# A change to a kernel

A Trainium2 kernel in raw Bass. Each change is traced through the code before it is run; then its result is given, and at the end why.

## The inputs

The reference program's inputs, by name, type and shape:

~~~text
x: float32 [32, 128, 32, 32]
L0_conv_gamma: float32 [128]
L0_conv_beta: float32 [128]
L0_conv_w_in: float32 [256, 128]
L0_conv_b_in: float32 [256]
L0_conv_w_ih: float32 [512, 256]
L0_conv_b_ih: float32 [512]
L0_conv_w_hh: float32 [512, 512]
L0_conv_b_hh: float32 [512]
L0_conv_w_out: float32 [128, 512]
L0_conv_b_out: float32 [128]
L1_attn_Wq: float32 [128, 128]
L1_attn_bq: float32 [128]
L1_attn_Wk: float32 [128, 128]
L1_attn_bk: float32 [128]
L1_attn_Wv: float32 [128, 128]
L1_attn_bv: float32 [128]
L1_attn_Wo: float32 [128, 128]
L1_attn_bo: float32 [128]
L1_attn_Ws: float32 [128, 1]
L1_attn_bs: float32 [1]
L1_ffn_gate_w: float32 [64, 128]
L1_ffn_gate_b: float32 [64]
L1_ffn_weight1: float32 [64, 129, 512]
L1_ffn_weight2: float32 [64, 513, 128]
~~~

## The kernel

This version passes the check below. Parts that the changes do not touch are left out, as marked.

~~~python
from contextlib import ExitStack
import concourse.bass as bass
from concourse import mybir
from concourse.alu_op_type import AluOpType as ALU
F32 = mybir.dt.float32
F16 = mybir.dt.float16
I32 = mybir.dt.int32
ACT = mybir.ActivationFunctionType
AX_X = mybir.AxisListType.X
B, C, L = 32, 128, 1024
GROUPS = 32
RIN, RH = 256, 512
KI, KH = RIN // 128, RH // 128
T = 8
NBLK = L // T
E, H, TOPK = 64, 512, 8
KE = H // 128
Q = 128
NQ = L // Q
WINDOW, STRIDE, FIRST = 128, 64, 4
NG = FIRST + L // STRIDE - 1
W_TOP = 2.0 ** 14
H_SCALE = 2.0 ** 12
NEG = -1.0e30
DECAY = 0.9048374180359595
SCALE = 1.0 / C ** 0.5
ACT_ID = ACT.Identity
class Chain:
    def __init__(self, eng, sem, base=0):
        self.eng, self.sem, self.base, self.n = eng, sem, base, 0
    def step(self, ins):
        self.n += 1
        ins.then_inc(self.sem, 1)
        self.eng.wait_ge(self.sem, self.base + self.n)
class Store:
    def __init__(self, nc, ctx):
        self.nc, self.ctx = nc, ctx
    def sb(self, name, shape, dt=F32):
        t = self.ctx.enter_context(self.nc.sbuf_tensor(name, shape, dt))
        return t
    def ps(self, name, shape, dt=F32):
        return self.ctx.enter_context(self.nc.psum_tensor(name, shape, dt))
    def sem(self, name):
        return self.ctx.enter_context(self.nc.semaphore(name))
def load_and_norm(nc, d, x_sb, scale_cb, shift_cb):
    NLOAD = 8
    PER = B // NLOAD
    with ExitStack() as ctx:
        st = Store(nc, ctx)
# ... lines 50 to 74 left out
        with nc.Block() as block:
            @block.sync
            def _(sp):
                sp.dma_start(group_mean[:], d["c_group_mean"]).then_inc(params_loaded, 16)
                sp.dma_start(gamma[:], d["L0_conv_gamma"]).then_inc(params_loaded, 16)
                sp.dma_start(beta[:], d["L0_conv_beta"]).then_inc(params_loaded, 16)
                for i in range(NLOAD):
                    sp.dma_start(x_sb[:, i * PER:(i + 1) * PER, :],
                                 xd[i * PER:(i + 1) * PER].rearrange("b c l -> c b l")).then_inc(x_loaded[i], 16)
            @block.tensor
            def _(pe):
                pe.wait_ge(params_loaded, 48)
                pe.wait_ge(moments_ready, 2)
                nc.tensor.matmul(ps_gn[:].rearrange("p a b -> p (a b)"), group_mean[:],
                                 moments[:].rearrange("p a b -> p (a b)")).then_inc(group_ready, 1)
            @block.gpsimd
            def _(pool):
                nc.gpsimd.memset(half_neg[:], -0.5).then_inc(pow_ready, 1)
                pool.wait_ge(pow_ready, 1)
                pool.wait_ge(var_ready, 1)
                nc.gpsimd.tensor_tensor(gr[:], t2[:], half_neg[:], ALU.pow).then_inc(rstd_ready, 1)
                pool.wait_ge(var_ready, 2)
                nc.gpsimd.tensor_tensor(bn[:, 3:4], bn[:, 2:3], half_neg[:, 0:1], ALU.pow).then_inc(rstd_ready, 1)
            @block.vector
            def _(dve):
# ... lines 100 to 131 left out
                ch.step(v.tensor_reduce(bn[:, 4:5], e2[:], AX_X, ALU.add))
                v.tensor_scalar(bn[:, 2:3], bn[:, 4:5], 1.0 / B, 1e-5, ALU.mult, ALU.add).then_inc(var_ready, 1)
                dve.wait_ge(rstd_ready, 2)
                dve.wait_ge(params_loaded, 48)
# ... lines 136 to 140 left out
def rnn_layer(nc, d, x_sb, scale_cb, shift_cb, ln_r, ln_mr, spikes):
    with ExitStack() as ctx:
        st = Store(nc, ctx)
        w_in = st.sb("w_in", [C, RIN])
        w_ih = st.sb("w_ih", [128, KI, RH])
        xg_all = st.sb("xg_all", [128, 2, T, KH, B])
        w_hh = xg_all[:].rearrange("p a t k b -> p (a t k b)").rearrange("p (k m) -> p k m", k=KH)
        w_out = st.sb("w_out", [128, KH, C])
        b_in = st.sb("b_in", [128, KI])
        b_ih = st.sb("b_ih", [128, KH])
        b_hh = st.sb("b_hh", [128, KH])
        b_g = st.sb("b_g", [128, KH])
        b_out = st.sb("b_out", [C, 1])
        stat_w = st.sb("stat_w", [C, 2, 32])
        ws = st.sb("ws", [C, 1])
        bs = st.sb("bs", [B, 1])
        mean_w = st.sb("mean_w", [C, C])
        w_abs = st.sb("w_abs", [128, 4])
        w_scale = st.sb("w_scale", [128, 2])
        w_hi = st.sb("w_hi", [128, KH, RH], F16)
        w_lo = st.sb("w_lo", [128, KH, RH], F16)
        h_hi = [st.sb(f"h_hi{p}", [128, KH, T, B], F16) for p in range(2)]
        h_lo = [st.sb(f"h_lo{p}", [128, KH, T, B], F16) for p in range(2)]
        h = [st.sb(f"h{p}", [128, KH, T, B]) for p in range(2)]
        xg = [xg_all[:, p] for p in range(2)]
        pre = [[st.sb(f"pre{s}{i}", [128, 2, B]) for i in range(2)] for s in "ab"]
        xn = st.sb("xn", [C, T, B])
        xn_s = st.sb("xn_s", [C, T, B])
        tz = st.sb("tz", [128, KI, T * B])
        inp = st.sb("inp", [128, KI, T * B])
        y = [st.sb(f"y{p}", [C, T, B]) for p in range(2)]
        ysq = st.sb("ysq", [C, T, B])
        rows = st.sb("rows", [96, B, T])
        sm = st.sb("sm", [B, 3, T])
# ... lines 175 to 180 left out
        ps_h = [[st.ps(f"ps_h{s}{i}", [128, 512]) for i in range(2)] for s in "ab"]
        ps_xg = [st.ps(f"ps_xg{i}", [128, 2, T * B]) for i in range(2)]
        ps_z = st.ps("ps_z", [128, KI, T * B])
        ps_y = st.ps("ps_y", [128, 512])
        loaded = st.sem("rnn_loaded")
        setup = st.sem("rnn_setup")
        mean_ready = st.sem("mean_ready")
        psum_ready = [st.sem(f"psum_ready_{s}") for s in "ab"]
        pre_ready = [st.sem(f"pre_ready_{s}") for s in "ab"]
        h_ready = [st.sem(f"h_ready_{s}") for s in "ab"]
        hi_ready = [st.sem(f"hi_ready_{s}") for s in "ab"]
        lo_ready = [st.sem(f"lo_ready_{s}") for s in "ab"]
        w_step = st.sem("w_step")
        w_max = st.sem("w_max")
# ... lines 195 to 199 left out
        tz_ready = st.sem("tz_ready")
        inp_ready = st.sem("inp_ready")
        xgp_ready = st.sem("xgp_ready")
        xg_ready = st.sem("xg_ready")
        yp_ready = st.sem("yp_ready")
        y_ready = st.sem("y_ready")
        ysq_ready = st.sem("ysq_ready")
        y_stored = st.sem("y_stored")
        stp_ready = st.sem("stp_ready")
# ... lines 209 to 212 left out
        lif_step = st.sem("lif_step")
        spk_ready = st.sem("spk_ready")
        NLOADS = 11
        SETUP = 8
        def tokens(g):
            return x_sb[:, :, bass.ds(g * T, T)].rearrange("c b l -> c l b")
        with nc.Block() as block:
            @block.sync
            def _(sp):
                for dst, name in ((w_in, "L0_conv_w_in"), (w_ih, "L0_conv_w_ih"),
                                  (w_out, "L0_conv_w_out"), (b_in, "L0_conv_b_in"), (b_ih, "L0_conv_b_ih"),
                                  (b_hh, "L0_conv_b_hh"), (b_out, "L0_conv_b_out"), (ws, "L1_attn_Ws"),
                                  (mean_w, "c_mean")):
                    sp.dma_start(dst[:], d[name]).then_inc(loaded, 16)
                sp.dma_start(w_hh, d["L0_conv_w_hh"]).then_inc(loaded, 16)
                sp.dma_start(bs[:], d["L1_attn_bs"].partition_broadcast(B)).then_inc(loaded, 16)
                def move(g):
                    sp.wait_ge(rows_ready, g + 1)
                    if not isinstance(g, int) or g > 0:
# ... lines 232 to 236 left out
                with sp.Fori(1, NBLK) as g:
                    move(g)
                sp.wait_ge(rows_moved, 48 * NBLK)
            def pe_inproj(pe, g):
                pe.wait_ge(xn_ready, g + 1)
                if not isinstance(g, int) or g > 0:
                    pe.wait_ge(inp_ready, g)
                for m in range(KI):
                    last = nc.tensor.matmul(ps_z[:, m, :], w_in[:, m * 128:(m + 1) * 128],
                                            xn[:].rearrange("c t b -> c (t b)"), start=(m == 0), stop=True,
                                            skip_group_check=True)
                last.then_inc(z_ready, 1)
            def pe_xgate(pe, g, m):
                if m == 0:
                    pe.wait_ge(inp_ready, g + 1)
                if m % 2 == 0 and (not isinstance(g, int) or g > 0):
                    pe.wait_ge(xg_ready, 2 * g - 1 + m // 2)
# ... lines 254 to 257 left out
                if m % 2 == 1:
                    last.then_inc(xgp_ready, 1)
            def pe_yproj(pe, g, p, half):
                if half == 0 and (not isinstance(g, int) or g > 0):
                    pe.wait_ge(rows_ready, g)
                pe.wait_ge(h_ready[half], (g + 1) * T)
                for k in (0, 1) if half == 0 else (2, 3):
                    last = nc.tensor.matmul(ps_y[:, 0:T * B], w_out[:, k, :],
                                            h[p][:, k].rearrange("q t b -> q (t b)"), start=(k == 0),
                                            stop=(k == KH - 1), skip_group_check=True)
                if half == 1:
                    last.then_inc(yp_ready, 1)
            def pe_stats(pe, g, p):
                pe.wait_ge(y_ready, g + 1)
                for i in range(2):
                    nc.tensor.matmul(ps_y[32 * i:32 * i + 32, 0:T * B], stat_w[:, i, :],
                                     y[p][:].rearrange("c t b -> c (t b)"), start=True, stop=True)
                pe.wait_ge(ysq_ready, g + 1)
                nc.tensor.matmul(ps_y[64:96, 0:T * B], stat_w[:, 0, :], ysq[:].rearrange("c t b -> c (t b)"),
                                 start=True, stop=True).then_inc(stp_ready, 1)
            def pe_block(pe, g, p, ahead1=True, ahead2=True, behind=True):
                for s in range(T):
                    i = s % 2
                    q, r = (p, s - 1) if s else (1 - p, T - 1)
                    def mm(half, ks, w, hx, first=False, last=False):
                        for k in ks:
                            for m in (2 * half, 2 * half + 1):
                                ins = nc.tensor.matmul(ps_h[half][i][:, (m % 2) * B:(m % 2 + 1) * B],
                                                       w[:, k, m * 128:(m + 1) * 128], hx[q][:, k, r, :],
                                                       start=(first and k == 0 and m % 2 == 0), stop=last,
                                                       skip_group_check=True)
                        if last:
                            ins.then_inc(psum_ready[half], 1)
                    pe.wait_ge(hi_ready[0], g * T + s + 1)
                    for half in range(2):
                        mm(half, (0, 1), w_hi, h_hi, first=True)
                        mm(half, (0, 1), w_lo, h_hi)
                    pe.wait_ge(lo_ready[0], g * T + s + 1)
                    for half in range(2):
                        mm(half, (0, 1), w_hi, h_lo)
                    pe.wait_ge(hi_ready[1], g * T + s + 1)
                    mm(0, (2, 3), w_hi, h_hi)
                    mm(0, (2, 3), w_lo, h_hi)
                    pe.wait_ge(lo_ready[1], g * T + s + 1)
                    mm(0, (2, 3), w_hi, h_lo, last=True)
                    mm(1, (2, 3), w_hi, h_hi)
                    mm(1, (2, 3), w_lo, h_hi)
                    mm(1, (2, 3), w_hi, h_lo, last=True)
                    if s < 4 and ahead1:
                        pe_xgate(pe, g + 1, s)
                    if s in (4, 5) and behind:
                        pe_yproj(pe, g - 1, 1 - p, s - 4)
                    if s == 6 and ahead2:
                        pe_inproj(pe, g + 2)
                    if s == 7 and behind:
                        pe_stats(pe, g - 1, 1 - p)
            def act_z(act, g):
                act.wait_ge(z_ready, g + 1)
                if not isinstance(g, int) or g > 0:
                    act.wait_ge(inp_ready, g)
                for m in range(KI):
                    last = nc.scalar.activation(tz[:, m, :], ps_z[:, m, :], ACT.Tanh, bias=b_in[:, m:m + 1])
                last.then_inc(tz_ready, 1)
            def act_xg(act, g, p, half):
                act.wait_ge(xgp_ready, 2 * g + half + 1)
                for m in (2 * half, 2 * half + 1):
                    last = nc.scalar.activation(xg[p][:, :, m, :],
                                                ps_xg[half][:, m % 2, :].rearrange("q (t b) -> q t b", b=B),
                                                ACT_ID, bias=b_g[:, m:m + 1])
                last.then_inc(xg_ready, 1)
            def act_rows(act, g):
                act.wait_ge(stp_ready, g + 1)
                if not isinstance(g, int) or g > 0:
                    act.wait_ge(rows_moved, 48 * g)
                nc.scalar.copy(rows[:].rearrange("q b t -> q t b"),
                               ps_y[0:96, 0:T * B].rearrange("q (t b) -> q t b", b=B)).then_inc(rows_ready, 1)
            def act_block(act, g, p, ahead1=True, ahead2=True, behind2=True):
                for s in range(T):
                    for half in range(2):
                        act.wait_ge(pre_ready[half], g * T + s + 1)
                        nc.scalar.activation(h[p][:, 2 * half:2 * half + 2, s, :], pre[half][s % 2][:], ACT.Tanh
                                             ).then_inc(h_ready[half], 1)
                    if s == 0 and behind2:
                        act_rows(act, g - 2)
                    if s in (1, 3) and ahead1:
                        act_xg(act, g + 1, 1 - p, s // 2)
                    if s == 6 and ahead2:
                        act_z(act, g + 2)
            def dve_inp(dve, g):
                dve.wait_ge(tz_ready, g + 1)
                if not isinstance(g, int) or g > 0:
                    dve.wait_ge(xgp_ready, 2 * g)
                for m in range(KI):
                    last = nc.vector.scalar_tensor_tensor(inp[:, m, :], ps_z[:, m, :], b_in[:, m:m + 1],
                                                          tz[:, m, :], ALU.add, ALU.subtract)
                last.then_inc(inp_ready, 1)
            def dve_y(dve, g, p, free=True):
                dve.wait_ge(yp_ready, g + 1)
                if free:
                    dve.wait_ge(y_stored, g - 1)
                nc.vector.scalar_tensor_tensor(y[p][:], ps_y[:, 0:T * B].rearrange("c (t b) -> c t b", b=B),
                                               b_out[:, 0:1], tokens(g), ALU.add, ALU.add).then_inc(y_ready, 1)
            def dve_var(dve, g):
                dve.wait_ge(rows_moved, 48 * g + 48)
                ch = Chain(dve, var_step, g * 2)
                ch.step(nc.vector.tensor_tensor(ln_t[:, 0, :], sm[:, 0, :], sm[:, 0, :], ALU.mult))
                ch.step(nc.vector.tensor_tensor(ln_t[:, 1, :], sm[:, 2, :], ln_t[:, 0, :], ALU.subtract))
                nc.vector.tensor_scalar(ln_t[:, 2, :], ln_t[:, 1, :], 0.0, 1e-5, ALU.max, ALU.add
                                        ).then_inc(sm_ready, 1)
            def dve_lif(dve, g, p, s):
                if s == 0:
                    dve.wait_ge(cur_ready, g + 1)
# ... lines 370 to 375 left out
                    nc.vector.tensor_scalar(spikes[:, bass.ds(g * T, T)], memp[:], 1.0, None, ALU.is_ge
                                            ).then_inc(spk_ready, 1)
                    dve.wait_ge(spk_ready, g + 1)
            def dve_block(dve, g, p, ahead2=True, behind=True, behind2=True, behind3=True):
                dve.wait_ge(xg_ready, 2 * g + 2)
                for s in range(T):
                    for half in range(2):
                        dve.wait_ge(psum_ready[half], g * T + s + 1)
                        nc.vector.scalar_tensor_tensor(
                            pre[half][s % 2][:].rearrange("q m b -> q (m b)"), ps_h[half][s % 2][:, 0:2 * B],
                            w_scale[:, 1:2], xg[p][:, s, 2 * half:2 * half + 2, :].rearrange("q m b -> q (m b)"),
                            ALU.mult, ALU.add).then_inc(pre_ready[half], 1)
                    for half in range(2):
                        ks = slice(2 * half, 2 * half + 2)
                        dve.wait_ge(h_ready[half], g * T + s + 1)
                        nc.vector.tensor_scalar(h_hi[p][:, ks, s, :], h[p][:, ks, s, :], H_SCALE, None, ALU.mult
                                                ).then_inc(hi_ready[half], 1)
                        dve.wait_ge(hi_ready[half], g * T + s + 2)
                        nc.vector.scalar_tensor_tensor(h_lo[p][:, ks, s, :], h[p][:, ks, s, :], H_SCALE,
                                                       h_hi[p][:, ks, s, :], ALU.mult, ALU.subtract
                                                       ).then_inc(lo_ready[half], 1)
                    if s == 4 and behind2:
                        dve_var(dve, g - 2)
                    if s == 5 and behind:
                        dve_y(dve, g - 1, 1 - p, behind3)
                    if behind3:
                        dve_lif(dve, g - 3, 1 - p, s)
                    if s == 7 and ahead2:
                        dve_inp(dve, g + 2)
            def pool_xn(pool, g):
                if not isinstance(g, int) or g > 0:
                    pool.wait_ge(z_ready, g)
                nc.gpsimd.tensor_tensor(xn_s[:], tokens(g), scale_cb[:].unsqueeze(1).to_broadcast([C, T, B]),
                                        ALU.mult).then_inc(xn_step, 1)
                pool.wait_ge(xn_step, g + 1)
                nc.gpsimd.tensor_tensor(xn[:], xn_s[:], shift_cb[:].unsqueeze(1).to_broadcast([C, T, B]),
                                        ALU.add).then_inc(xn_ready, 1)
            def pool_y(pool, g, p):
                pool.wait_ge(y_ready, g + 1)
                if not isinstance(g, int) or g > 0:
                    pool.wait_ge(stp_ready, g)
                nc.gpsimd.tensor_tensor(ysq[:], y[p][:], y[p][:], ALU.mult).then_inc(ysq_ready, 1)
                nc.gpsimd.tensor_copy(tokens(g), y[p][:]).then_inc(y_stored, 1)
            def pool_ln(pool, g, p, free=True):
                pool.wait_ge(sm_ready, g + 1)
                mean, dot = sm[:, 0, :], sm[:, 1, :]
# ... lines 422 to 428 left out
                    pool.wait_ge(spk_ready, g - 1)
                nc.gpsimd.tensor_tensor(cur[p][:], ln_t[:, 4, :], bs[:, 0:1].to_broadcast([B, T]), ALU.add
                                        ).then_inc(cur_ready, 1)
            def pool_block(pool, g, p, ahead2=True, behind=True, behind2=True, behind3=True):
                if behind2:
                    pool_ln(pool, g - 2, p, behind3)
                if ahead2:
                    pool_xn(pool, g + 2)
                if behind:
                    pool_y(pool, g - 1, 1 - p)
            FRONT, TAIL = 4, 2
            def run(eng, one):
                for g in range(FRONT):
                    one(eng, g, g % 2)
                with eng.Fori(0, (NBLK - FRONT - TAIL) // 2) as it:
                    for q in range(2):
                        one(eng, it * 2 + (FRONT + q), q)
                for g in range(NBLK - TAIL, NBLK):
                    one(eng, g, g % 2)
            def near(g, lo=0, hi=NBLK):
                return not isinstance(g, int) or lo <= g < hi
            @block.tensor
            def _(pe):
                pe.wait_ge(loaded, 16 * NLOADS)
                nc.tensor.matmul(ps_y[:, 0:1], mean_w[:], ws[:]).then_inc(mean_ready, 1)
                pe.wait_ge(setup, SETUP)
                pe_inproj(pe, 0)
                for m in range(KH):
                    pe_xgate(pe, 0, m)
                pe_inproj(pe, 1)
                run(pe, lambda e, g, p: pe_block(e, g, p, near(g + 1), near(g + 2), near(g - 1)))
                pe_yproj(pe, NBLK - 1, 1, 0)
                pe_yproj(pe, NBLK - 1, 1, 1)
                pe_stats(pe, NBLK - 1, 1)
            @block.scalar
            def _(act):
                act.wait_ge(loaded, 16 * NLOADS)
                act.wait_ge(setup, SETUP)
                act_z(act, 0)
                act_xg(act, 0, 0, 0)
                act_xg(act, 0, 0, 1)
                act_z(act, 1)
                run(act, lambda e, g, p: act_block(e, g, p, near(g + 1), near(g + 2), near(g - 2)))
                act_rows(act, NBLK - 2)
                act_rows(act, NBLK - 1)
            @block.vector
            def _(dve):
                v = nc.vector
                dve.wait_ge(loaded, 16 * NLOADS)
                v.tensor_reduce(w_abs[:, 0:1], w_hh.rearrange("p k m -> p (k m)"), AX_X, ALU.max,
                                apply_absolute_value=True).then_inc(w_max, 1)
                v.memset(mem[:], 0.0).then_inc(setup, 1)
                v.memset(half_neg[:], -0.5).then_inc(setup, 1)
                v.memset(one8[:], 1.0).then_inc(setup, 1)
                v.tensor_tensor(b_g[:], b_ih[:], b_hh[:], ALU.add).then_inc(setup, 1)
                for half in range(2):
                    ks = slice(2 * half, 2 * half + 2)
                    v.memset(h_hi[1][:, ks, T - 1, :], 0.0).then_inc(hi_ready[half], 1)
                    v.memset(h_lo[1][:, ks, T - 1, :], 0.0).then_inc(lo_ready[half], 1)
                dve.wait_ge(w_max, 2)
                ch = Chain(dve, w_step)
                ch.step(v.tensor_scalar(w_abs[:, 2:3], w_abs[:, 1:2], 1e-30, None, ALU.max))
                ch.step(v.tensor_scalar(w_abs[:, 3:4].bitcast(I32), w_abs[:, 2:3].bitcast(I32), 0x7F800000, None,
                                        ALU.bitwise_and))
                ch.step(v.reciprocal(w_abs[:, 2:3], w_abs[:, 3:4]))
                ch.step(v.tensor_scalar(w_scale[:, 0:1], w_abs[:, 2:3], W_TOP, None, ALU.mult))
                v.tensor_scalar(w_scale[:, 1:2], w_abs[:, 3:4], 1.0 / (W_TOP * H_SCALE), None, ALU.mult
                                ).then_inc(setup, 1)
                ch.step(v.tensor_scalar(w_hi[:], w_hh, w_scale[:, 0:1], None, ALU.mult))
                v.scalar_tensor_tensor(w_lo[:], w_hh, w_scale[:, 0:1], w_hi[:], ALU.mult, ALU.subtract
                                       ).then_inc(setup, 1)
                dve.wait_ge(mean_ready, 1)
                ch.step(v.tensor_tensor(w_abs[:, 2:3], ws[:], ps_y[:, 0:1], ALU.subtract))
                v.memset(stat_w[:, 0, :], 1.0 / C).then_inc(setup, 1)
                v.tensor_copy(stat_w[:, 1, :], w_abs[:, 2:3].to_broadcast([C, 32])).then_inc(setup, 1)
                dve.wait_ge(setup, SETUP)
                dve_inp(dve, 0)
                dve_inp(dve, 1)
                run(dve, lambda e, g, p: dve_block(e, g, p, near(g + 2), near(g - 1), near(g - 2), near(g - 3)))
                dve_y(dve, NBLK - 1, 1)
                dve_var(dve, NBLK - 2)
                for s in range(T):
                    dve_lif(dve, NBLK - 3, 1, s)
                dve_var(dve, NBLK - 1)
                for g in (NBLK - 2, NBLK - 1):
                    for s in range(T):
                        dve_lif(dve, g, g % 2, s)
            @block.gpsimd
            def _(pool):
                pool.wait_ge(w_max, 1)
                nc.gpsimd.partition_all_reduce(w_abs[:, 1:2], w_abs[:, 0:1], 128, bass.bass_isa.ReduceOp.max
                                               ).then_inc(w_max, 1)
                pool.wait_ge(setup, SETUP)
                pool.wait_ge(loaded, 16 * NLOADS)
                pool_xn(pool, 0)
                pool_xn(pool, 1)
                run(pool, lambda e, g, p: pool_block(e, g, p, near(g + 2), near(g - 1), near(g - 2), near(g - 3)))
                pool_ln(pool, NBLK - 2, 0)
                pool_y(pool, NBLK - 1, 1)
                pool_ln(pool, NBLK - 1, 1)
def after(g, n=1):
    return not isinstance(g, int) or g >= n
def apart(eng, sem):
    eng.sem_inc(sem, 1)
# ... lines 533 to 542 left out
        st = Store(nc, ctx)
# ... lines 544 to 553 left out
        loaded = st.sem("mask_loaded")
        ready = st.sem("mask_inputs_ready")
        counted = st.sem("counted")
        step = st.sem("mask_step")
# ... lines 558 to 560 left out
            def _(sp):
                for dst, name in ((tri, "c_tri"), (wv_t, "L1_attn_Wv"), (wo, "L1_attn_Wo"), (bv, "L1_attn_bv")):
                    sp.dma_start(dst[:], d[name]).then_inc(loaded, 16)
                sp.dma_start(d["s_ln"][0], ln_r[:]).then_inc(saved, 16)
                sp.dma_start(d["s_ln"][1], ln_mr[:]).then_inc(saved, 16)
                sp.wait_ge(saved, 32)
            @block.tensor
            def _(pe):
                pe.wait_ge(ready, 1)
                for h in range(2):
                    last = nc.tensor.matmul(ps_n[:, h, :], ones[:], spikes[:, h * 512:(h + 1) * 512])
                last.then_inc(counted, 1)
                pe.wait_ge(loaded, 64)
                nc.tensor.matmul(ps_w[:, 0, 0:C], wv_t[:], wo[:])
                pe.wait_ge(ready, 2)
                nc.tensor.matmul(ps_w[:, 1, 0:C], bv_cols[:], wo[:]).then_inc(counted, 1)
# ... lines 577 to 599 left out
def attention(nc, d, x_sb, mask, wvo, bvo):
    NK = 2 * Q + NG
    LAG_T, LAG_V = 2, 3
    with ExitStack() as ctx:
        st = Store(nc, ctx)
# ... lines 605 to 622 left out
        loaded = st.sem("attn_loaded")
# ... lines 624 to 877 left out
def route(nc, d, x_sb, pooled):
    NP = B // 2
    GONE = -3.0e38
    with ExitStack() as ctx:
        st = Store(nc, ctx)
# ... lines 883 to 905 left out
        loaded = st.sem("route_loaded")
# ... lines 907 to 1136 left out
def experts(nc, d, pooled):
    G = 4
    NGRP = E // G
    with ExitStack() as ctx:
        st = Store(nc, ctx)
# ... lines 1142 to 1154 left out
        loaded = st.sem("experts_loaded")
# ... lines 1156 to 1220 left out
            def _(pool):
                def one(g, half, p):
                    if after(g, 2):
                        pool.wait_ge(h_done, g - 1)
                    apart(pool, waits_apart)
                    nc.gpsimd.tensor_copy(xe[p][:], pooled[:, bass.ds(g * G, G), :]).then_inc(xe_ready, 1)
                pipelined(pool, NGRP, 2, 0, one)
# ... lines 1228 to 1255 left out
def combine(nc, d, x_sb, out):
    NP = B // 2
    with ExitStack() as ctx:
        st = Store(nc, ctx)
# ... lines 1260 to 1268 left out
            def _(act):
                def one(j, half, jp):
                    if after(j, 2):
                        act.wait_ge(mm_done, 4 * j - 4)
                    act.dma_start(wn[jp][:], d["s_wn"][bass.ds(j, 1)].rearrange("j e l -> (j e) l")
                                  ).then_inc(in_loaded[jp], 16)
                    act.dma_start(oe[jp][:], d["s_oe"][bass.ds(j * 2, 2)].rearrange("b e o -> (b e) o")
                                  ).then_inc(in_loaded[jp], 16)
                pipelined(act, NP, 2, 0, one)
# ... lines 1278 to 1290 left out
            def _(dve):
                def one(j, half, jp):
                    for q in range(2):
                        for h in range(2):
                            k = 2 * q + h
                            dve.wait_ge(mm_done, 4 * j + k + 1)
                            xs = x_sb[:, bass.ds(j * 2 + q, 1), h * 512:(h + 1) * 512].rearrange("c b l -> c (b l)")
                            nc.vector.tensor_tensor(xs, ps[4 * jp + k][:], xs, ALU.add).then_inc(added, 1)
                pipelined(dve, NP, 2, 0, one)
            @block.sync
            def _(sp):
                with sp.Fori(0, B) as b:
                    sp.wait_ge(added, b * 2 + 2)
                    sp.dma_start(out[bass.ds(b, 1)].rearrange("b c l -> c (b l)"),
                                 x_sb[:, bass.ds(b, 1), :].rearrange("c b l -> c (b l)")).then_inc(stored, 16)
                sp.wait_ge(stored, 16 * B)
def build(nc, d, out):
    with ExitStack() as ctx:
        st = Store(nc, ctx)
# ... lines 1310 to 1330 left out
def kernel(**inputs):
# ... lines 1332 to 1337 left out
    ch = np.arange(C)
# ... lines 1339 to 1373 left out
    for name, v in a.items():
        arrays["in_" + name] = np.ascontiguousarray(v)
        d[name] = nc.dram_tensor("in_" + name, v.shape, F32, kind="ExternalInput").ap()
    out = nc.dram_tensor("out_y", (B, C, L), F32, kind="ExternalOutput").ap()
    d["s_ln"] = nc.dram_tensor("s_ln", (2, B, L), F32, kind="Internal").ap()
    d["s_wn"] = nc.dram_tensor("s_wn", (B // 2, 2 * E, L), F32, kind="Internal").ap()
    d["s_oe"] = nc.dram_tensor("s_oe", (B, E, C), F32, kind="Internal").ap()
# ... lines 1381 to 1384 left out
~~~

## The check

Each version is built for the chip and then run in the instruction-level simulator with its race detector on. The run must end, and the outputs must be finite and agree with the reference within bounds. A version can fail by a data race, a semaphore race, a deadlock, NaN or inf, wrong values, a read of memory that it has not written, or a refusal by the build. The simulator fills memory that was never written with NaN and refuses most reads of bytes that still belong to an earlier tile. The race detector takes semaphore waits and drains, with what follows from them, as order. Queue order serves between TensorE's matmuls and transposes, except in the row-tile case below; on another engine it does not order a compute instruction's write after an earlier compute instruction's read, whatever the distance. It also counts as data races, when nothing orders them, two engines on one PSUM bank and 32-partition quadrant, reads included; two matmuls from different row tiles of one tiling mode into one bank and quadrant; and two Pool instructions in which different Q7 cores both read or both write the same 16 partitions, the cores being counted from each operand's start partition. A wait on an engine's compute instruction covers its earlier compute instructions. Most reads of SBUF or PSUM bytes last written under another tensor's name are refused, padding included.

## Change 1, to the kernel above

~~~diff
--- before.py
+++ after.py
@@ -20,7 +20,7 @@
 WINDOW, STRIDE, FIRST = 128, 64, 4
 NG = FIRST + L // STRIDE - 1
 W_TOP = 2.0 ** 14
-H_SCALE = 2.0 ** 12
+LO_SCALE = 2.0 ** 12
 NEG = -1.0e30
 DECAY = 0.9048374180359595
 SCALE = 1.0 / C ** 0.5
@@ -145,7 +145,6 @@
         w_ih = st.sb("w_ih", [128, KI, RH])
         xg_all = st.sb("xg_all", [128, 2, T, KH, B])
         w_hh = xg_all[:].rearrange("p a t k b -> p (a t k b)").rearrange("p (k m) -> p k m", k=KH)
-        w_out = st.sb("w_out", [128, KH, C])
         b_in = st.sb("b_in", [128, KI])
         b_ih = st.sb("b_ih", [128, KH])
         b_hh = st.sb("b_hh", [128, KH])
@@ -155,20 +154,28 @@
         ws = st.sb("ws", [C, 1])
         bs = st.sb("bs", [B, 1])
         mean_w = st.sb("mean_w", [C, C])
-        w_abs = st.sb("w_abs", [128, 4])
-        w_scale = st.sb("w_scale", [128, 2])
+        w_abs = st.sb("w_abs", [128, 4, 2])
+        w_scale = st.sb("w_scale", [128, 2, 2])
         w_hi = st.sb("w_hi", [128, KH, RH], F16)
         w_lo = st.sb("w_lo", [128, KH, RH], F16)
+        w_hi_s = st.sb("w_hi_s", [128, KH, RH], F16)
+        o_hi = st.sb("o_hi", [128, KH, C], F16)
+        o_lo = st.sb("o_lo", [128, KH, C], F16)
+        o_hi_s = st.sb("o_hi_s", [128, KH, C], F16)
+        ws_c = st.sb("ws_c", [C, 1])
         h_hi = [st.sb(f"h_hi{p}", [128, KH, T, B], F16) for p in range(2)]
         h_lo = [st.sb(f"h_lo{p}", [128, KH, T, B], F16) for p in range(2)]
-        h = [st.sb(f"h{p}", [128, KH, T, B]) for p in range(2)]
+        h = [st.sb(f"h_{s}", [128, 2, B]) for s in "ab"]
+        hi4 = [st.sb(f"hi4_{s}", [128, 2, B], F16) for s in "ab"]
         xg = [xg_all[:, p] for p in range(2)]
         pre = [[st.sb(f"pre{s}{i}", [128, 2, B]) for i in range(2)] for s in "ab"]
         xn = st.sb("xn", [C, T, B])
         xn_s = st.sb("xn_s", [C, T, B])
         tz = st.sb("tz", [128, KI, T * B])
+        w_out = tz[:].rearrange("p k n -> p (k n)").rearrange("p (k m) -> p k m", k=KH)
         inp = st.sb("inp", [128, KI, T * B])
-        y = [st.sb(f"y{p}", [C, T, B]) for p in range(2)]
+        yb = st.sb("yb", [C, T, B])
+        y = st.sb("y", [C, T, B])
         ysq = st.sb("ysq", [C, T, B])
         rows = st.sb("rows", [96, B, T])
         sm = st.sb("sm", [B, 3, T])
@@ -187,8 +194,9 @@
         mean_ready = st.sem("mean_ready")
         psum_ready = [st.sem(f"psum_ready_{s}") for s in "ab"]
         pre_ready = [st.sem(f"pre_ready_{s}") for s in "ab"]
+        hi_ready = [st.sem(f"hi_ready_{s}") for s in "ab"]
         h_ready = [st.sem(f"h_ready_{s}") for s in "ab"]
-        hi_ready = [st.sem(f"hi_ready_{s}") for s in "ab"]
+        hi4_ready = [st.sem(f"hi4_ready_{s}") for s in "ab"]
         lo_ready = [st.sem(f"lo_ready_{s}") for s in "ab"]
         w_step = st.sem("w_step")
         w_max = st.sem("w_max")
@@ -202,6 +210,7 @@
         xgp_ready = st.sem("xgp_ready")
         xg_ready = st.sem("xg_ready")
         yp_ready = st.sem("yp_ready")
+        yb_ready = st.sem("yb_ready")
         y_ready = st.sem("y_ready")
         ysq_ready = st.sem("ysq_ready")
         y_stored = st.sem("y_stored")
@@ -213,18 +222,19 @@
         lif_step = st.sem("lif_step")
         spk_ready = st.sem("spk_ready")
         NLOADS = 11
-        SETUP = 8
+        SETUP = 12
         def tokens(g):
             return x_sb[:, :, bass.ds(g * T, T)].rearrange("c b l -> c l b")
         with nc.Block() as block:
             @block.sync
             def _(sp):
                 for dst, name in ((w_in, "L0_conv_w_in"), (w_ih, "L0_conv_w_ih"),
-                                  (w_out, "L0_conv_w_out"), (b_in, "L0_conv_b_in"), (b_ih, "L0_conv_b_ih"),
+                                  (b_in, "L0_conv_b_in"), (b_ih, "L0_conv_b_ih"),
                                   (b_hh, "L0_conv_b_hh"), (b_out, "L0_conv_b_out"), (ws, "L1_attn_Ws"),
                                   (mean_w, "c_mean")):
                     sp.dma_start(dst[:], d[name]).then_inc(loaded, 16)
                 sp.dma_start(w_hh, d["L0_conv_w_hh"]).then_inc(loaded, 16)
+                sp.dma_start(w_out, d["L0_conv_w_out"]).then_inc(loaded, 16)
                 sp.dma_start(bs[:], d["L1_attn_bs"].partition_broadcast(B)).then_inc(loaded, 16)
                 def move(g):
                     sp.wait_ge(rows_ready, g + 1)
@@ -258,20 +268,21 @@
                 if m % 2 == 1:
                     last.then_inc(xgp_ready, 1)
             def pe_yproj(pe, g, p, half):
-                if half == 0 and (not isinstance(g, int) or g > 0):
+                if half == 0 and after(g):
                     pe.wait_ge(rows_ready, g)
-                pe.wait_ge(h_ready[half], (g + 1) * T)
-                for k in (0, 1) if half == 0 else (2, 3):
-                    last = nc.tensor.matmul(ps_y[:, 0:T * B], w_out[:, k, :],
-                                            h[p][:, k].rearrange("q t b -> q (t b)"), start=(k == 0),
-                                            stop=(k == KH - 1), skip_group_check=True)
+                for k in (2 * half, 2 * half + 1):
+                    for n, (w, hx) in enumerate(((o_hi, h_hi), (o_lo, h_hi), (o_hi_s, h_lo))):
+                        last = nc.tensor.matmul(ps_y[:, 0:T * B], w[:, k, :],
+                                                hx[p][:, k].rearrange("q t b -> q (t b)"),
+                                                start=(k == 0 and n == 0), stop=(k == KH - 1 and n == 2),
+                                                skip_group_check=True)
                 if half == 1:
                     last.then_inc(yp_ready, 1)
-            def pe_stats(pe, g, p):
+            def pe_stats(pe, g):
                 pe.wait_ge(y_ready, g + 1)
                 for i in range(2):
                     nc.tensor.matmul(ps_y[32 * i:32 * i + 32, 0:T * B], stat_w[:, i, :],
-                                     y[p][:].rearrange("c t b -> c (t b)"), start=True, stop=True)
+                                     y[:].rearrange("c t b -> c (t b)"), start=True, stop=True)
                 pe.wait_ge(ysq_ready, g + 1)
                 nc.tensor.matmul(ps_y[64:96, 0:T * B], stat_w[:, 0, :], ysq[:].rearrange("c t b -> c (t b)"),
                                  start=True, stop=True).then_inc(stp_ready, 1)
@@ -288,29 +299,30 @@
                                                        skip_group_check=True)
                         if last:
                             ins.then_inc(psum_ready[half], 1)
+                    lo_chunks, hi_chunks = (0, 1), (2, 3)
                     pe.wait_ge(hi_ready[0], g * T + s + 1)
                     for half in range(2):
-                        mm(half, (0, 1), w_hi, h_hi, first=True)
-                        mm(half, (0, 1), w_lo, h_hi)
+                        mm(half, lo_chunks, w_hi, h_hi, first=True)
+                        mm(half, lo_chunks, w_lo, h_hi)
+                    pe.wait_ge(hi_ready[1], g * T + s + 1)
+                    mm(0, hi_chunks, w_hi, h_hi)
+                    mm(0, hi_chunks, w_lo, h_hi)
                     pe.wait_ge(lo_ready[0], g * T + s + 1)
-                    for half in range(2):
-                        mm(half, (0, 1), w_hi, h_lo)
-                    pe.wait_ge(hi_ready[1], g * T + s + 1)
-                    mm(0, (2, 3), w_hi, h_hi)
-                    mm(0, (2, 3), w_lo, h_hi)
+                    mm(0, lo_chunks, w_hi_s, h_lo)
+                    mm(1, lo_chunks, w_hi_s, h_lo)
                     pe.wait_ge(lo_ready[1], g * T + s + 1)
-                    mm(0, (2, 3), w_hi, h_lo, last=True)
-                    mm(1, (2, 3), w_hi, h_hi)
-                    mm(1, (2, 3), w_lo, h_hi)
-                    mm(1, (2, 3), w_hi, h_lo, last=True)
-                    if s < 4 and ahead1:
-                        pe_xgate(pe, g + 1, s)
-                    if s in (4, 5) and behind:
-                        pe_yproj(pe, g - 1, 1 - p, s - 4)
-                    if s == 6 and ahead2:
+                    mm(0, hi_chunks, w_hi_s, h_lo, last=True)
+                    mm(1, hi_chunks, w_hi, h_hi)
+                    mm(1, hi_chunks, w_lo, h_hi)
+                    mm(1, hi_chunks, w_hi_s, h_lo, last=True)
+                    if s in (0, 1) and behind:
+                        pe_yproj(pe, g - 1, 1 - p, s)
+                    if s in (2, 3, 5, 6) and ahead1:
+                        pe_xgate(pe, g + 1, (2, 3, 5, 6).index(s))
+                    if s == 4 and behind:
+                        pe_stats(pe, g - 1)
+                    if s == 7 and ahead2:
                         pe_inproj(pe, g + 2)
-                    if s == 7 and behind:
-                        pe_stats(pe, g - 1, 1 - p)
             def act_z(act, g):
                 act.wait_ge(z_ready, g + 1)
                 if not isinstance(g, int) or g > 0:
@@ -331,32 +343,38 @@
                     act.wait_ge(rows_moved, 48 * g)
                 nc.scalar.copy(rows[:].rearrange("q b t -> q t b"),
                                ps_y[0:96, 0:T * B].rearrange("q (t b) -> q t b", b=B)).then_inc(rows_ready, 1)
-            def act_block(act, g, p, ahead1=True, ahead2=True, behind2=True):
+            def act_y(act, g):
+                act.wait_ge(yp_ready, g + 1)
+                if after(g):
+                    act.wait_ge(y_ready, g)
+                nc.scalar.activation(yb[:], ps_y[:, 0:T * B].rearrange("c (t b) -> c t b", b=B), ACT_ID,
+                                     bias=b_out[:, 0:1], scale=w_scale[:, 1, 1:2]).then_inc(yb_ready, 1)
+            def act_block(act, g, p, ahead1=True, ahead2=True, behind=True):
                 for s in range(T):
                     for half in range(2):
                         act.wait_ge(pre_ready[half], g * T + s + 1)
-                        nc.scalar.activation(h[p][:, 2 * half:2 * half + 2, s, :], pre[half][s % 2][:], ACT.Tanh
-                                             ).then_inc(h_ready[half], 1)
-                    if s == 0 and behind2:
-                        act_rows(act, g - 2)
-                    if s in (1, 3) and ahead1:
-                        act_xg(act, g + 1, 1 - p, s // 2)
-                    if s == 6 and ahead2:
+                        nc.scalar.activation(h_hi[p][:, 2 * half:2 * half + 2, s, :], pre[half][s % 2][:],
+                                             ACT.Tanh).then_inc(hi_ready[half], 1)
+                        nc.scalar.activation(h[half][:], pre[half][s % 2][:], ACT.Tanh).then_inc(h_ready[half], 1)
+                    if s == 1 and behind:
+                        act_y(act, g - 1)
+                    if s == 3 and ahead1:
+                        act_xg(act, g + 1, 1 - p, 0)
+                    if s == 4 and behind:
+                        act_rows(act, g - 1)
+                    if s == 6 and ahead1:
+                        act_xg(act, g + 1, 1 - p, 1)
+                    if s == 7 and ahead2:
                         act_z(act, g + 2)
-            def dve_inp(dve, g):
-                dve.wait_ge(tz_ready, g + 1)
-                if not isinstance(g, int) or g > 0:
-                    dve.wait_ge(xgp_ready, 2 * g)
-                for m in range(KI):
-                    last = nc.vector.scalar_tensor_tensor(inp[:, m, :], ps_z[:, m, :], b_in[:, m:m + 1],
-                                                          tz[:, m, :], ALU.add, ALU.subtract)
-                last.then_inc(inp_ready, 1)
-            def dve_y(dve, g, p, free=True):
-                dve.wait_ge(yp_ready, g + 1)
-                if free:
-                    dve.wait_ge(y_stored, g - 1)
-                nc.vector.scalar_tensor_tensor(y[p][:], ps_y[:, 0:T * B].rearrange("c (t b) -> c t b", b=B),
-                                               b_out[:, 0:1], tokens(g), ALU.add, ALU.add).then_inc(y_ready, 1)
+            def dve_inp(dve, g, m):
+                if m == 0:
+                    dve.wait_ge(tz_ready, g + 1)
+                    if after(g):
+                        dve.wait_ge(xgp_ready, 2 * g)
+                ins = nc.vector.scalar_tensor_tensor(inp[:, m, :], ps_z[:, m, :], b_in[:, m:m + 1], tz[:, m, :],
+                                                     ALU.add, ALU.subtract)
+                if m == KI - 1:
+                    ins.then_inc(inp_ready, 1)
             def dve_var(dve, g):
                 dve.wait_ge(rows_moved, 48 * g + 48)
                 ch = Chain(dve, var_step, g * 2)
@@ -376,32 +394,30 @@
                     nc.vector.tensor_scalar(spikes[:, bass.ds(g * T, T)], memp[:], 1.0, None, ALU.is_ge
                                             ).then_inc(spk_ready, 1)
                     dve.wait_ge(spk_ready, g + 1)
-            def dve_block(dve, g, p, ahead2=True, behind=True, behind2=True, behind3=True):
+            def dve_block(dve, g, p, ahead1=True, behind=True, behind2=True):
                 dve.wait_ge(xg_ready, 2 * g + 2)
                 for s in range(T):
                     for half in range(2):
                         dve.wait_ge(psum_ready[half], g * T + s + 1)
                         nc.vector.scalar_tensor_tensor(
                             pre[half][s % 2][:].rearrange("q m b -> q (m b)"), ps_h[half][s % 2][:, 0:2 * B],
-                            w_scale[:, 1:2], xg[p][:, s, 2 * half:2 * half + 2, :].rearrange("q m b -> q (m b)"),
+                            w_scale[:, 1, 0:1], xg[p][:, s, 2 * half:2 * half + 2, :].rearrange("q m b -> q (m b)"),
                             ALU.mult, ALU.add).then_inc(pre_ready[half], 1)
                     for half in range(2):
                         ks = slice(2 * half, 2 * half + 2)
+                        dve.wait_ge(hi_ready[half], g * T + s + 2)
+                        nc.vector.tensor_scalar(hi4[half][:], h_hi[p][:, ks, s, :], LO_SCALE, None, ALU.mult
+                                                ).then_inc(hi4_ready[half], 1)
                         dve.wait_ge(h_ready[half], g * T + s + 1)
-                        nc.vector.tensor_scalar(h_hi[p][:, ks, s, :], h[p][:, ks, s, :], H_SCALE, None, ALU.mult
-                                                ).then_inc(hi_ready[half], 1)
-                        dve.wait_ge(hi_ready[half], g * T + s + 2)
-                        nc.vector.scalar_tensor_tensor(h_lo[p][:, ks, s, :], h[p][:, ks, s, :], H_SCALE,
-                                                       h_hi[p][:, ks, s, :], ALU.mult, ALU.subtract
-                                                       ).then_inc(lo_ready[half], 1)
-                    if s == 4 and behind2:
-                        dve_var(dve, g - 2)
-                    if s == 5 and behind:
-                        dve_y(dve, g - 1, 1 - p, behind3)
-                    if behind3:
-                        dve_lif(dve, g - 3, 1 - p, s)
-                    if s == 7 and ahead2:
-                        dve_inp(dve, g + 2)
+                        dve.wait_ge(hi4_ready[half], g * T + s + 1)
+                        nc.vector.scalar_tensor_tensor(h_lo[p][:, ks, s, :], h[half][:], LO_SCALE, hi4[half][:],
+                                                       ALU.mult, ALU.subtract).then_inc(lo_ready[half], 1)
+                    if s in (0, 1) and ahead1:
+                        dve_inp(dve, g + 1, s)
+                    if behind2:
+                        dve_lif(dve, g - 2, p, s)
+                    if s == 7 and behind:
+                        dve_var(dve, g - 1)
             def pool_xn(pool, g):
                 if not isinstance(g, int) or g > 0:
                     pool.wait_ge(z_ready, g)
@@ -410,12 +426,14 @@
                 pool.wait_ge(xn_step, g + 1)
                 nc.gpsimd.tensor_tensor(xn[:], xn_s[:], shift_cb[:].unsqueeze(1).to_broadcast([C, T, B]),
                                         ALU.add).then_inc(xn_ready, 1)
-            def pool_y(pool, g, p):
+            def pool_y(pool, g):
+                pool.wait_ge(yb_ready, g + 1)
+                if after(g):
+                    pool.wait_ge(stp_ready, g)
+                nc.gpsimd.tensor_tensor(y[:], yb[:], tokens(g), ALU.add).then_inc(y_ready, 1)
                 pool.wait_ge(y_ready, g + 1)
-                if not isinstance(g, int) or g > 0:
-                    pool.wait_ge(stp_ready, g)
-                nc.gpsimd.tensor_tensor(ysq[:], y[p][:], y[p][:], ALU.mult).then_inc(ysq_ready, 1)
-                nc.gpsimd.tensor_copy(tokens(g), y[p][:]).then_inc(y_stored, 1)
+                nc.gpsimd.tensor_tensor(ysq[:], y[:], y[:], ALU.mult).then_inc(ysq_ready, 1)
+                nc.gpsimd.tensor_copy(tokens(g), y[:]).then_inc(y_stored, 1)
             def pool_ln(pool, g, p, free=True):
                 pool.wait_ge(sm_ready, g + 1)
                 mean, dot = sm[:, 0, :], sm[:, 1, :]
@@ -429,13 +447,12 @@
                     pool.wait_ge(spk_ready, g - 1)
                 nc.gpsimd.tensor_tensor(cur[p][:], ln_t[:, 4, :], bs[:, 0:1].to_broadcast([B, T]), ALU.add
                                         ).then_inc(cur_ready, 1)
-            def pool_block(pool, g, p, ahead2=True, behind=True, behind2=True, behind3=True):
-                if behind2:
-                    pool_ln(pool, g - 2, p, behind3)
+            def pool_block(pool, g, p, ahead2=True, behind=True, behind2=True):
                 if ahead2:
                     pool_xn(pool, g + 2)
                 if behind:
-                    pool_y(pool, g - 1, 1 - p)
+                    pool_y(pool, g - 1)
+                    pool_ln(pool, g - 1, 1 - p, behind2)
             FRONT, TAIL = 4, 2
             def run(eng, one):
                 for g in range(FRONT):
@@ -457,9 +474,11 @@
                     pe_xgate(pe, 0, m)
                 pe_inproj(pe, 1)
                 run(pe, lambda e, g, p: pe_block(e, g, p, near(g + 1), near(g + 2), near(g - 1)))
+                for half in range(2):
+                    pe.wait_ge(lo_ready[half], L + 1)
                 pe_yproj(pe, NBLK - 1, 1, 0)
                 pe_yproj(pe, NBLK - 1, 1, 1)
-                pe_stats(pe, NBLK - 1, 1)
+                pe_stats(pe, NBLK - 1)
             @block.scalar
             def _(act):
                 act.wait_ge(loaded, 16 * NLOADS)
@@ -468,14 +487,16 @@
                 act_xg(act, 0, 0, 0)
                 act_xg(act, 0, 0, 1)
                 act_z(act, 1)
-                run(act, lambda e, g, p: act_block(e, g, p, near(g + 1), near(g + 2), near(g - 2)))
-                act_rows(act, NBLK - 2)
+                run(act, lambda e, g, p: act_block(e, g, p, near(g + 1), near(g + 2), near(g - 1)))
+                act_y(act, NBLK - 1)
                 act_rows(act, NBLK - 1)
             @block.vector
             def _(dve):
                 v = nc.vector
                 dve.wait_ge(loaded, 16 * NLOADS)
-                v.tensor_reduce(w_abs[:, 0:1], w_hh.rearrange("p k m -> p (k m)"), AX_X, ALU.max,
+                v.tensor_reduce(w_abs[:, 0, 0:1], w_hh.rearrange("p k m -> p (k m)"), AX_X, ALU.max,
+                                apply_absolute_value=True)
+                v.tensor_reduce(w_abs[:, 0, 1:2], w_out.rearrange("p k m -> p (k m)"), AX_X, ALU.max,
                                 apply_absolute_value=True).then_inc(w_max, 1)
                 v.memset(mem[:], 0.0).then_inc(setup, 1)
                 v.memset(half_neg[:], -0.5).then_inc(setup, 1)
@@ -487,44 +508,41 @@
                     v.memset(h_lo[1][:, ks, T - 1, :], 0.0).then_inc(lo_ready[half], 1)
                 dve.wait_ge(w_max, 2)
                 ch = Chain(dve, w_step)
-                ch.step(v.tensor_scalar(w_abs[:, 2:3], w_abs[:, 1:2], 1e-30, None, ALU.max))
-                ch.step(v.tensor_scalar(w_abs[:, 3:4].bitcast(I32), w_abs[:, 2:3].bitcast(I32), 0x7F800000, None,
+                ch.step(v.tensor_scalar(w_abs[:, 3, :], w_abs[:, 1, :], 1e-30, None, ALU.max))
+                ch.step(v.tensor_scalar(w_abs[:, 2, :].bitcast(I32), w_abs[:, 3, :].bitcast(I32), 0x7F800000, None,
                                         ALU.bitwise_and))
-                ch.step(v.reciprocal(w_abs[:, 2:3], w_abs[:, 3:4]))
-                ch.step(v.tensor_scalar(w_scale[:, 0:1], w_abs[:, 2:3], W_TOP, None, ALU.mult))
-                v.tensor_scalar(w_scale[:, 1:2], w_abs[:, 3:4], 1.0 / (W_TOP * H_SCALE), None, ALU.mult
-                                ).then_inc(setup, 1)
-                ch.step(v.tensor_scalar(w_hi[:], w_hh, w_scale[:, 0:1], None, ALU.mult))
-                v.scalar_tensor_tensor(w_lo[:], w_hh, w_scale[:, 0:1], w_hi[:], ALU.mult, ALU.subtract
-                                       ).then_inc(setup, 1)
+                ch.step(v.reciprocal(w_abs[:, 3, :], w_abs[:, 2, :]))
+                ch.step(v.tensor_scalar(w_scale[:, 0, :], w_abs[:, 3, :], W_TOP, None, ALU.mult))
+                v.tensor_scalar(w_scale[:, 1, :], w_abs[:, 2, :], 1.0 / W_TOP, None, ALU.mult).then_inc(setup, 1)
+                for i, (w, hi, lo, hi_s) in enumerate(((w_hh, w_hi, w_lo, w_hi_s), (w_out, o_hi, o_lo, o_hi_s))):
+                    scale = w_scale[:, 0, i:i + 1]
+                    ch.step(v.tensor_scalar(hi[:], w, scale, None, ALU.mult))
+                    v.scalar_tensor_tensor(lo[:], w, scale, hi[:], ALU.mult, ALU.subtract).then_inc(setup, 1)
+                    v.tensor_scalar(hi_s[:], hi[:], 1.0 / LO_SCALE, None, ALU.mult).then_inc(setup, 1)
                 dve.wait_ge(mean_ready, 1)
-                ch.step(v.tensor_tensor(w_abs[:, 2:3], ws[:], ps_y[:, 0:1], ALU.subtract))
+                ch.step(v.tensor_tensor(ws_c[:], ws[:], ps_y[:, 0:1], ALU.subtract))
                 v.memset(stat_w[:, 0, :], 1.0 / C).then_inc(setup, 1)
-                v.tensor_copy(stat_w[:, 1, :], w_abs[:, 2:3].to_broadcast([C, 32])).then_inc(setup, 1)
+                v.tensor_copy(stat_w[:, 1, :], ws_c[:].to_broadcast([C, 32])).then_inc(setup, 1)
                 dve.wait_ge(setup, SETUP)
-                dve_inp(dve, 0)
-                dve_inp(dve, 1)
-                run(dve, lambda e, g, p: dve_block(e, g, p, near(g + 2), near(g - 1), near(g - 2), near(g - 3)))
-                dve_y(dve, NBLK - 1, 1)
-                dve_var(dve, NBLK - 2)
+                dve_inp(dve, 0, 0)
+                dve_inp(dve, 0, 1)
+                run(dve, lambda e, g, p: dve_block(e, g, p, near(g + 1), near(g - 1), near(g - 2)))
                 for s in range(T):
-                    dve_lif(dve, NBLK - 3, 1, s)
+                    dve_lif(dve, NBLK - 2, 0, s)
                 dve_var(dve, NBLK - 1)
-                for g in (NBLK - 2, NBLK - 1):
-                    for s in range(T):
-                        dve_lif(dve, g, g % 2, s)
+                for s in range(T):
+                    dve_lif(dve, NBLK - 1, 1, s)
             @block.gpsimd
             def _(pool):
                 pool.wait_ge(w_max, 1)
-                nc.gpsimd.partition_all_reduce(w_abs[:, 1:2], w_abs[:, 0:1], 128, bass.bass_isa.ReduceOp.max
+                nc.gpsimd.partition_all_reduce(w_abs[:, 1, :], w_abs[:, 0, :], 128, bass.bass_isa.ReduceOp.max
                                                ).then_inc(w_max, 1)
                 pool.wait_ge(setup, SETUP)
                 pool.wait_ge(loaded, 16 * NLOADS)
                 pool_xn(pool, 0)
                 pool_xn(pool, 1)
-                run(pool, lambda e, g, p: pool_block(e, g, p, near(g + 2), near(g - 1), near(g - 2), near(g - 3)))
-                pool_ln(pool, NBLK - 2, 0)
-                pool_y(pool, NBLK - 1, 1)
+                run(pool, lambda e, g, p: pool_block(e, g, p, near(g + 2), near(g - 1), near(g - 2)))
+                pool_y(pool, NBLK - 1)
                 pool_ln(pool, NBLK - 1, 1)
 def after(g, n=1):
     return not isinstance(g, int) or g >= n
~~~

### Trace

1. Hunks in the diff's order.
- `H_SCALE` becomes `LO_SCALE`, still 4096.
- `w_out` is dropped as a tensor. `w_abs` becomes [128,4,2] and `w_scale` [128,2,2]. New: `w_hi_s`, `o_hi`, `o_lo`, `o_hi_s`, `ws_c`, `hi4`, `yb`. `h` shrinks to two [128,2,B] tiles, `y` becomes single, and `w_out` is now a view of `tz`.
- Semaphores `hi4_ready` and `yb_ready` are added, and `hi_ready` is declared earlier.
- `SETUP` goes from 8 to 12. The load of `w_out` moves out of the loop.
- `pe_yproj`: three fp16 products per chunk, `h_ready` wait removed. `pe_stats` uses the single `y`.
- `pe_block`: new order of products, `w_hi_s` with `h_lo`, other slots for side work.
- `act_y` is new. ACT writes `h_hi` and `h`. `act_rows` handles g-1.
- `dve_inp` is split by m, `dve_y` is gone, and DVE makes `hi4` and `h_lo`.
- `pool_y` adds the residual. `pool_ln` handles g-1.
- Tails: PE waits for `lo_ready` at L+1, and `act_y` is added.
- DVE setup: two reduces, a two-column chain, a loop over two weights, `ws_c`. Pool reduces two columns.

2. Space. Removed: `w_out` 2048 bytes per partition and `h` 2 x 4096 = 8192. Added: `w_hi_s` 4096, three `o_*` tiles at 1024 each = 3072, `h` 2 x 256, `hi4` 2 x 128, and small columns. `yb` plus `y` equals the two old `y` tiles at 1024 each. The total shrinks by about 2.3 KiB, so space is no concern.

3. Does the view fit, and are the bytes loaded? `tz` has KI * T * B = 2 * 256 = 512 floats, and `w_out` needs KH * C = 4 * 128 = 512. The writing DMA goes through `tz` itself, so the name is the same. Loads: the loop holds w_in, w_ih, b_in, b_ih, b_hh, b_out, ws and mean_w, which is 8; with `w_hh`, `w_out` and `bs` the count is 11 = `NLOADS`. `dve.wait_ge(loaded, 16 * NLOADS)` at 176 precedes both reduces.

4. Reduce and chain. The first `tensor_reduce` into `w_abs[:, 0, 0:1]` carries no increment, and the second carries `w_max`. A wait on the second covers the earlier one, so Pool's `pool.wait_ge(w_max, 1)` orders both columns. Pool then raises `w_max` to 2 and DVE waits for 2. The chain writes row 3 from row 1, row 2 from row 3, row 3 from row 2, then `w_scale[:, 0, :]`, each followed by its own wait on `w_step`. No operand there is stale.

5. Weight splitting. For i=0 the `hi` write is stepped, then `lo` and `hi_s` read it. `lo` and `hi_s` are separate tensors. For i=1 the same holds with `w_out`. The read of `w_scale[:, 0, i:i+1]` follows a stepped write. Nothing unordered appears.

6. Does `setup` reach its new constant? Baseline first: mem, half_neg, one8 and `b_g` give 4; `w_scale[:, 1:2]` gives 5; `w_lo` gives 6; the `stat_w` memset and copy give 8. That equals the old `SETUP = 8`.
New version, by value after each increment:
- `v.memset(mem[:], 0.0)` 1, `half_neg` 2, `one8` 3, `b_g` 4.
- `v.tensor_scalar(w_scale[:, 1, :], ...)` 5.
- i=0: `lo` 6, `hi_s` 7.
- i=1: `lo` 8, `hi_s` 9.
- `stat_w[:, 0, :]` 10, `stat_w[:, 1, :]` 11.
The sum is 11, while the constant is 12. The `ch.step` calls raise `w_step`, not `setup`, and the h memsets raise `hi_ready` and `lo_ready`.

7. Could an unseen line supply the twelfth? The DVE setup block is printed whole from its `loaded` wait to `dve.wait_ge(setup, SETUP)`. Before their own `setup` waits, PE issues only the `mean_w` matmul with `mean_ready`, ACT issues nothing, and Pool issues only the reduction on `w_max`. SP's loads raise `loaded`. The omitted part of `move` follows `sp.wait_ge(rows_ready, g + 1)`, and the `pe_xgate`, `dve_lif` and `pool_ln` omissions are all called after the `setup` wait. The diff has no hunk in the omitted lines, and the baseline tally closes at 8 with nothing hidden. So no twelfth increment can run ahead of the waits.

8. Consequence. DVE stops at `dve.wait_ge(setup, SETUP)` with the semaphore at 11. PE, ACT and Pool stop at their waits for the same 12. SP stops at `rows_ready` >= 1, which only `act_rows` raises. Nobody can move.

9. Is there an earlier fault? The mean matmul writes `ps_y[:, 0:1]`, and DVE reads it after `mean_ready`. `ws_c` is stepped before the `stat_w` copy. `partition_all_reduce` takes two columns in and two out over 128 channels; the Trainium skill does not say more about its width, but nothing printed rules it out. ScalarE's [P,1] scale operand in `act_y` is allowed by the Trainium skill's "ScalarE: Activation LUTs" page, and its fp16 output goes to SBUF. No refusal is visible.

10. Remaining places, all past the stop. At s=0 of block g, `pe_yproj(g-1)` follows `lo_ready[0]` and `lo_ready[1]` at g*T+1, which cover the last step of block g-1, and the tail adds L+1 for both. `hi_ready` starts at 1 from the DVE memset, and ACT's step s makes g*T+s+2, matching DVE's wait. `dve_inp(g+1)` at s=0,1 gives `inp_ready` g+2, which `pe_inproj(g+2)` and `act_z(g+2)` need at s=7. `act_y(g-1)` waits for `y_ready` g-1 before overwriting `yb`. For `ps_y`, `act_rows(g-1)` comes before `pe_yproj(g)` through `rows_ready`. These counts agree.

11. Weighing. The only fault found is the shortfall of one in `setup`. It is certain on every schedule and is met before the recurrent loop starts. The setup phase before it shows no race or bad read. The forecast is a hang in `rnn_layer`, with four engines waiting for `setup` >= 12 at value 11.

Verdict before the run: it deadlocks (chance of passing: 3 in 100).

### Result

The version deadlocked.

~~~text
DeadlockException: Deadlock detected!
simulate(): machine quiescent with 5 timeline(s) still parked — deadlock:
  The program has branches, so an instruction said to be still to come may never run.
  Core 0: DVE is stuck at I-4761 (EventSemaphore, just before kernel.py:374): rnn_setup (Sem117) is 11 and must be >= 12. Everything found on this core that adds to it has run; DVE I-4759 (TensorCopy, kernel.py:525) is the last in program order.
  Core 0: PE is stuck at I-483 (EventSemaphore, just before kernel.py:255): rnn_setup (Sem117) is 11 and must be >= 12. Everything found on this core that adds to it has run; DVE I-4759 (TensorCopy, kernel.py:525) is the last in program order.
  Core 0: ACT is stuck at I-4142 (EventSemaphore, just before kernel.py:331): rnn_setup (Sem117) is 11 and must be >= 12. Everything found on this core that adds to it has run; DVE I-4759 (TensorCopy, kernel.py:525) is the last in program order.
  Core 0: PL is stuck at I-6252 (EventSemaphore, just before kernel.py:424): rnn_setup (Sem117) is 11 and must be >= 12. Everything found on this core that adds to it has run; DVE I-4759 (TensorCopy, kernel.py:525) is the last in program order.
  Core 0: SP is stuck at I-460 (DMACopy, kernel.py:244): rows_ready (Sem133) is 0 and must be >= 1. ACT I-4249 (TensorCopy, kernel.py:344) would add 1, but comes 73 instructions after I-4142, where ACT is stuck; 7 more instructions would add to it.
~~~

## Trying a fix

Step 6 found this fault: DVE, PE, ACT and PL all report `rnn_setup` at 11 against 12, and SP waits on `rows_ready` behind ACT. The message says every addition has run. Since the eleven increments cover all setup work, a repair only needs the constant to match.

~~~diff
--- before.py
+++ after.py
@@ -223,5 +223,5 @@
         spk_ready = st.sem("spk_ready")
         NLOADS = 11
-        SETUP = 12
+        SETUP = 11
         def tokens(g):
             return x_sb[:, :, bass.ds(g * T, T)].rearrange("c b l -> c l b")
~~~

The eleventh increment sits on the last setup copy, into `stat_w[:, 1, :]`, so a wait for 11 covers every earlier DVE write and the last read of `w_out` before `tz` is reused. No bytes are added. The risk is a fault in the recurrent loop that the hang hid. The `hi4`, `yb`, `y` and `ps_y` reuses look ordered through the printed waits; the omitted lines of `move` and `pool_ln` remain a small doubt. Chance of passing: 91 in 100.

The patched version passed the check.

The run confirms that 11 lets the setup waits end and that no second fault fails this check behind them; the patched version was not run on a chip. The patch cures the fault: no access loses its order, because the last increment still follows all the setup work. It gives up neither overlap nor any part of the change. The printed code shows no other place to mend.

## Why change 1 failed

The deciding rule is that a wait above every increment the program can give never ends. It follows from the code. Before the change, `SETUP = 8` matched its eight increments, so the waits could end and still covered all the setup writes. The Trainium skill's "Debugging Trainium Hangs" page lists an unsatisfiable set of semaphore waits as a cause of hangs, so a chip would hang too (not run).

The trace in hindsight. Steps 6 and 7 decided it, and step 8 named the stuck engines as the message does. Two side remarks are off. Step 2's "shrinks by about 2.3 KiB" is slightly high: 10240 bytes removed against 7936 + 28 added is 2276 bytes, or 2.2 KiB. Step 9's "its fp16 output goes to SBUF", said of `act_y`, is false: `yb` is declared with the default `F32`; the fp16 output is the `h_hi` tanh in `act_block`. The message found no further increment, which bears out step 7, and the patched version settles the doubt about the two-column `partition_all_reduce` for this check. Step 7 places the omitted parts behind printed waits, so the count of eleven does not rest on them.

To carry over. When a change adds or removes increments on a setup semaphore waited on by a hand-written constant, or changes that constant, recount every increment that can run before those waits, loop passes included, and compare the total with the constant.
